# A change to a kernel

A Trainium2 kernel in raw Bass. Each change is traced through the code before it is run; then its result is given, and at the end why.

## The inputs

From the reference program:

~~~python
kernel_name = 'mk_xattn_ffn_d1_seqx_r8_f1d4cc'
~~~

The reference program's inputs, by name, type and shape:

~~~text
x: float32 [16, 64, 512]
ctx_4096: float32 [16, 64, 512]
fside_Bx32xSxS2_0: float32 [16, 32, 64, 64]
mask_BxSxS2_bk0: bool [16, 64, 64]
L0_xattn_Wq: float32 [512, 4096]
L0_xattn_Wk: float32 [512, 4096]
L0_xattn_Wv: float32 [512, 4096]
L0_xattn_Wo: float32 [4096, 512]
L0_ffn_base_W: float32 [512, 512]
L0_ffn_base_b: float32 [512]
L0_ffn_router_W: float32 [15, 512]
L0_ffn_router_b: float32 [15]
L0_ffn_A: float32 [8, 16, 512]
L0_ffn_B: float32 [8, 512, 16]
L0_ffn_expert_map: int32 [15]
~~~

## The kernel

This version passes the check below. Parts that the changes do not touch are left out, as marked.

~~~python
from contextlib import ExitStack
import concourse.bass as bass
from concourse import mybir
F32 = mybir.dt.float32
F32R = mybir.dt.float32r
U32 = mybir.dt.uint32
U8 = mybir.dt.uint8
I32 = mybir.dt.int32
ALU = mybir.AluOpType
ACT = mybir.ActivationFunctionType
AX = mybir.AxisListType
P = 128
B, S, D, H, DH = 16, 64, 512, 32, 128
T = B * S
NT = T // P
DC = D // P
HALF = T // 2
NH = T // HALF
GH = 4
G = H // GH
GD = GH * DH
NB = B // 2
E, R, NR = 8, 16, 15
ER = E * R
ARW = 256
SCALE = float(DH) ** -0.5
LORA_SCALE = 2.0
EPS = 1e-5
NEG = -1e30
OPENING = []
for i in range(NT + 2):
    if i < NT:
# ... lines 33 to 45 stand in the diff
    ctx_d = ctx_in.rearrange("(a c) s d -> (c s) a d", c=2)
    out_d = out.rearrange("(a c) s d -> (c s) a d", c=2)
    wq_d = Wq.rearrange("(c p) n -> p c n", p=P)
    wk_d = Wk.rearrange("(c p) n -> p c n", p=P)
    wv_d = Wv.rearrange("(c p) n -> c p n", p=P)
# ... lines 51 to 56 left out
    with ExitStack() as stack:
        def sb(name, shape, dt=F32):
            return stack.enter_context(nc.sbuf_tensor(name, shape, dt))
        def bank(name):
            return stack.enter_context(nc.psum_tensor(name, [P, 512], F32))
        def sem(name):
            return stack.enter_context(nc.semaphore(name))
        xT_hi = sb("xT_hi", [P, DC, T], F32R)
        xT_lo = sb("xT_lo", [P, DC, T], F32R)
        cT_hi = sb("cT_hi", [P, DC * T], F32R)
        cT_lo = sb("cT_lo", [P, DC * T], F32R)
        wq_hi = sb("wq_hi", [P, DC, DH], F32R)
        wq_lo = sb("wq_lo", [P, DC, DH], F32R)
        wk_hi = sb("wk_hi", [P, DC, DH], F32R)
        wk_lo = sb("wk_lo", [P, DC, DH], F32R)
        wv_hi = sb("wv_hi", [P, DC, GD], F32R)
        wv_lo = sb("wv_lo", [P, DC, GD], F32R)
        wo_hi = sb("wo_hi", [P, 2, D], F32R)
        wo_lo = sb("wo_lo", [P, 2, D], F32R)
        oT_hi = sb("oT_hi", [P, 2, T], F32R)
        oT_lo = sb("oT_lo", [P, 2, T], F32R)
# ... lines 78 to 80 left out
        wo_raw = sb("wo_raw", [P, 2, D])
        bw_raw = sb("bw_raw", [P, DC, D])
# ... lines 83 to 87 left out
        qT = sb("qT", [P, T])
        kT = sb("kT", [P, T])
        bias = sb("bias", [P, NB, S])
# ... lines 91 to 99 left out
        ident = sb("ident", [P, P])
        xn = sb("xn", [P, 2, D])
# ... lines 102 to 107 left out
        bb = sb("bb", [P, D])
        rb = sb("rb", [P, NR])
# ... lines 110 to 143 stand in the diff
        stored = sem("stored")
        made0, made, mask_made, msk, sel_made = sem("made0"), sem("made"), sem("mask_made"), sem("msk"), sem("sel_made")
        warmed = sem("warmed")
        ln_step, ve_made, rstd_made, xn_made = sem("ln_step"), sem("ve_made"), sem("rstd_made"), sem("xn_made")
        turned, turned_hi, turned_lo = sem("turned"), sem("turned_hi"), sem("turned_lo")
        wq_h, wq_l, wk_h, wk_l = sem("wq_h"), sem("wq_l"), sem("wk_h"), sem("wk_l")
        wv_h, wv_l, wo_h, wo_l = sem("wv_h"), sem("wv_l"), sem("wo_h"), sem("wo_l")
        proj_full, proj_free = sem("proj_full"), sem("proj_free")
        bias_made, s_full, s_read = sem("bias_made"), sem("s_full"), sem("s_read")
        sm_step, sub_made, exp_made, p_made = sem("sm_step"), sem("sub_made"), sem("exp_made"), sem("p_made")
        t_full, t_lower, t_upper = sem("t_full"), sem("t_lower"), sem("t_upper")
# ... lines 155 to 164 stand in the diff
        def turn_of(step):
# ... lines 166 to 172 stand in the diff
                c = 2 * (n - DC)
                return (ar[part][:, c:c + 2, 0:ER + NR],
                        src[:, :].rearrange("p (c n) -> p c n", c=2)[:, :, 0:ER + NR])
            return bt[part], src[:, :]
        @block.sync
        def _(sp):
# ... lines 179 to 182 left out
            def load_bias(h):
                for f in range(2):
                    for i in range(2):
                        sp.dma_start(bias[64 * f:64 * f + 64, i::2, :],
                                     bias_d[f, i, bass.ds(h, 1)].rearrange("o q j k -> (o q) j k")
# ... lines 188 to 197 stand in the diff
                for i in range(2):
                    sp.dma_start(mask8[64 * f:64 * f + 64, i::2, :], mask_d[f, i]).then_inc(ld_mask, 16)
# ... lines 200 to 244 left out
        def _(pool):
# ... lines 246 to 269 left out
            for t in range(NT):
                rstd_of(NT + t)
                pool.wait_ge(xn_made, NT + t + 1)
# ... lines 273 to 280 stand in the diff
                act.wait_ge(proj_full, e + 1)
                nc.scalar.copy(dst, src).then_inc(proj_free, 1)
            def split_q(h):
                act.wait_ge(ld_wq, (h + 1) * 16)
                nc.scalar.copy(wq_hi[:, :, :], wq_raw[:, :, :]).then_inc(wq_h, 1)
            def split_k(h):
                act.wait_ge(ld_wk, (h + 1) * 16)
                nc.scalar.copy(wk_hi[:, :, :], wk_raw[:, :, :]).then_inc(wk_h, 1)
# ... lines 289 to 317 stand in the diff
                    base = g * PG + (P0 + 2 * NH * s)
                    act.wait_ge(sub_made, h + 1)
                    nc.scalar.activation(pr[:, :, :], sc[:, :, :], ACT.Exp).then_inc(exp_made, 1)
# ... lines 321 to 334 stand in the diff
                    if has_next(last, s, 2):
                        split_q(h + 2)
# ... lines 337 to 343 stand in the diff
                        project_out(base, 2, kT)
# ... lines 345 to 353 stand in the diff
            group(0)
# ... lines 355 to 371 stand in the diff
                nc.vector.tensor_tensor(dst, src, hi.bitcast(F32), ALU.subtract).then_inc(done, 1)
            def split_q(h):
                dve.wait_ge(wq_h, h + 1)
                lower(wq_lo[:, :, :], wq_raw[:, :, :], wq_hi[:, :, :], wq_l)
            def split_k(h):
                dve.wait_ge(wk_h, h + 1)
                lower(wk_lo[:, :, :], wk_raw[:, :, :], wk_hi[:, :, :], wk_l)
            def stats(n, t):
                b = n % 2
                nc.vector.bn_stats(st[:, b, :], y[:, t, :]).then_inc(ln_step, 1)
                dve.wait_ge(ln_step, 2 * n + 1)
                nc.vector.bn_aggr(mv[:, b, :], st[:, b, :]).then_inc(ln_step, 1)
                dve.wait_ge(ln_step, 2 * n + 2)
                nc.vector.tensor_scalar(ve[:, b:b + 1], mv[:, b, 1:2], EPS, None, ALU.add).then_inc(ve_made, 1)
            def normalise(n, t):
                b = n % 2
                dve.wait_ge(rstd_made, n + 1)
                if n >= 2:
                    dve.wait_ge(turned, turned_before(n))
                nc.vector.tensor_scalar(xn[:, b, :], y[:, t, :], mv[:, b, 0:1], rstd[:, b:b + 1],
                                        ALU.subtract, ALU.mult).then_inc(xn_made, 1)
# ... lines 393 to 421 stand in the diff
                    split_k(0)
            dve.wait_ge(ld_mask, 64)
            nc.vector.tensor_scalar(madd[:, :, :], mask8[:, :, :], -NEG, NEG, ALU.mult, ALU.add).then_inc(mask_made, 1)
            nc.vector.tensor_reduce(some[:, :], mask8[:, :, :], AX.X, ALU.max).then_inc(msk, 1)
            dve.wait_ge(ld_small, 48)
            nc.vector.tensor_copy(mapf[:, :], mapi[:, :]).then_inc(msk, 1)
# ... lines 428 to 435 stand in the diff
                    step = h * 4
                    dve.wait_ge(s_full, h + 1)
# ... lines 438 to 442 left out
                    nc.vector.tensor_reduce(mx[:, :], sc[:, :, :], AX.X, ALU.max).then_inc(sm_step, 1)
                    dve.wait_ge(sm_step, step + 1)
# ... lines 445 to 450 stand in the diff
                    nc.vector.reciprocal(rs[:, :], sm[:, :]).then_inc(sm_step, 1)
                    dve.wait_ge(sm_step, step + 3)
                    nc.vector.tensor_tensor(rs[:, :], rs[:, :], some[:, :], ALU.mult).then_inc(sm_step, 1)
                    dve.wait_ge(sm_step, step + 4)
# ... lines 455 to 474 stand in the diff
                    if has_next(last, s, 2):
                        split_q(h + 2)
# ... lines 477 to 572 stand in the diff
                mm.then_inc(turned, 1)
            WQ, WK = (wq_hi, wq_lo), (wk_hi, wk_lo)
# ... lines 575 to 613 stand in the diff
                        for b in [b for b in range(B) if b // 2 % 2 == half]:
                            blk = 2 * (b // 4) + b % 2
                            mm = nc.tensor.matmul(pS[64 * half:64 * half + 64, blk * S:(blk + 1) * S],
                                                  qT[:, b * S:(b + 1) * S], kT[:, b * S:(b + 1) * S],
                                                  start=True, stop=True)
                    mm.then_inc(s_full, 1)
                    if has_next(last, s, 1):
                        pe.wait_ge(wq_l, h + 2)
# ... lines 622 to 628 stand in the diff
                                                 pr[:, 2 * j:2 * j + 2, :].rearrange("p a k -> p (a k)"), ident[:, :])
                    mm.then_inc(t_full, 1)
                    if has_next(last, s, 1):
                        pe.wait_ge(wk_l, h + 2)
                        for half in range(NH):
                            project(base + (NH + half), half, WK, CT, half)
                    if s % 2 == 0 and not (first and s == 0):
# ... lines 636 to 645 stand in the diff
                        pe.wait_ge(o_lo, h * 2)
                    if s == 0:
                        pe.wait_ge(proj_free, g * PG + P0)
                        if first:
                            pe.wait_ge(made, 2)
                    for i in range(NH):
                        for q in range(NT // 2):
                            t = i * (NT // 2) + q
                            mm = nc.tensor.matmul(pO[i][:, q * P:(q + 1) * P], v[:, t, s * DH:(s + 1) * DH],
                                                  pT[:, t, :], start=True, stop=True)
                        mm.then_inc(o_full, 1)
# ... lines 657 to 670 stand in the diff
                            mm = nc.tensor.transpose(dst[:, o * P:(o + 1) * P], bw_raw[:, o, n * P:(n + 1) * P],
                                                     ident[:, :])
                    elif n < NFW - 1:
                        for i in range(2):
                            c = 2 * (n - DC) + i
                            nc.tensor.transpose(dst[:, i * ARW:i * ARW + ER], a_raw[:, c * P:(c + 1) * P],
                                                ident[:, :])
                            mm = nc.tensor.transpose(dst[:, i * ARW + ER:i * ARW + ER + NR],
                                                     r_raw[:, c * P:(c + 1) * P], ident[0:NR, 0:NR])
                    else:
                        for o in range(DC):
                            mm = nc.tensor.transpose(dst[:, o * P:(o + 1) * P], b_raw[:, o, :], ident[:, :])
                    mm.then_inc(fw_full, 1)
            group(0, first=True)
# ... lines 685 to 727 stand in the diff
def kernel(**inputs):
# ... lines 729 to 742 left out
~~~

## The check

Each version is built for the chip and then run in the instruction-level simulator with its race detector on. The run must end, and the outputs must be finite and agree with the reference within bounds. A version can fail by a data race, a semaphore race, a deadlock, NaN or inf, wrong values, a read of memory that it has not written, or a refusal by the build. The simulator fills memory that was never written with NaN and refuses most reads of bytes that still belong to an earlier tile.

## Change 1, to the kernel above

~~~diff
--- before.py
+++ after.py
@@ -33,13 +33,16 @@
         OPENING.append(("ctx", i))
     if i >= 2:
         OPENING.append(("x", i - 2))
-    if 1 <= i <= NT:
+    if 1 <= i < NT:
         OPENING.append(("v", i - 1))
-TURNED = [step for step in OPENING if step[0] != "v"]
-V0 = NT
-P0 = V0 + 2 * NH
+OPENING += [("k", 0), ("k", 1), ("q", 0), ("q", 1), ("v", NT - 1)]
+TURNED = [step for step in OPENING if step[0] in ("ctx", "x")]
+PROJECTED = [step for step in OPENING if step not in TURNED]
+P0 = len(PROJECTED)
 PG = GH * 2 * NH + NT
 NFW = DC + DC // 2 + 1
+NRB = NT // 2
+RB = 11
 def xattn_ffn(nc, x, ctx_in, bias_in, mask_in, Wq, Wk, Wv, Wo, base_W, base_b, router_W, router_b,
               A_in, B_in, emap, out):
     x_d = x.rearrange("(a c) s d -> (c s) a d", c=2)
@@ -110,34 +113,39 @@
         mapi = sb("mapi", [P, NR], I32)
         mapf = sb("mapf", [P, NR])
         onehot = sb("onehot", [P, E, NR])
-        lg = sb("lg", [P, NR])
-        top = sb("top", [P, 8])
-        nmax = sb("nmax", [P, 1])
-        ex = sb("ex", [P, NR])
-        esum = sb("esum", [P, 1])
-        rsum = sb("rsum", [P, 1])
-        left = sb("left", [P, NR])
-        kept = sb("kept", [P, NR])
-        ew = sb("ew", [P, E, NR])
-        we = sb("we", [P, E])
-        wn = sb("wn", [P, E])
-        hw = sb("hw", [P, ER])
-        hwT_hi = sb("hwT_hi", [P, P], F32R)
-        hwT_lo = sb("hwT_lo", [P, P], F32R)
+        lg = sb("lg", [P, NT, NR])
+        lmax = sb("lmax", [P, NT])
+        top = sb("top", [P, NT, 8])
+        ex = sb("ex", [P, NT, NR])
+        esum = sb("esum", [P, NT])
+        rsum = sb("rsum", [P, NT])
+        left = sb("left", [P, NT, NR])
+        kept = sb("kept", [P, NT, NR])
+        ew = sb("ew", [P, NRB, E, NR])
+        we = sb("we", [P, NT, E])
+        wn = sb("wn", [P, NT, E])
+        hw = sb("hw", [P, NT, ER])
+        hwT_hi = sb("hwT_hi", [P, 2, P], F32R)
+        hwT_lo = sb("hwT_lo", [P, 2, P], F32R)
         pP = [bank("pP0"), bank("pP1")]
         pY = [bank("pY0"), bank("pY1")]
         pS = bank("pS")
         pT_ = bank("pT_")
         pO = [bank("pO0"), bank("pO1")]
         pTurn = [pT_, pS, pO[0], pO[1]]
-        fw = [t[:, 0:DC * D].rearrange("p (c n) -> p c n", c=DC) for t in (cT_hi, cT_lo)]
-        ar = [t[:, DC * D:DC * D + DC * ARW].rearrange("p (c n) -> p c n", c=DC) for t in (cT_hi, cT_lo)]
-        bt = [t[:, DC * D + DC * ARW:DC * D + DC * ARW + D] for t in (cT_hi, cT_lo)]
+        pG = [pO[0], pO[1], pY[0], pY[1]]
+        pF = [pP[0], pP[1], pO[0]]
+        fw = (wv_hi, wv_lo)
+        last_oT = [t[:, 0:2 * T].rearrange("p (i t) -> p i t", i=2) for t in (cT_hi, cT_lo)]
+        ar = [t[:, 2 * T:2 * T + DC * ARW].rearrange("p (c n) -> p c n", c=DC) for t in (cT_hi, cT_lo)]
+        bt = [t[:, 2 * T + DC * ARW:2 * T + DC * ARW + D] for t in (cT_hi, cT_lo)]
+        last_wo = [[w[:, :, :].rearrange("p c n -> p (c n)") for w in pair]
+                   for pair in ((wq_hi, wk_hi), (wq_lo, wk_lo))]
         cTh = cT_hi[:, :].rearrange("p (c t) -> p c t", c=DC)
         cTl = cT_lo[:, :].rearrange("p (c t) -> p c t", c=DC)
-        ld_ctx = [sem(f"ld_ctx{i}") for i in range(4)]
-        ld_x = [sem(f"ld_x{i}") for i in range(4)]
-        ld_wv0 = sem("ld_wv0")
+        ld_ctx = [sem(f"ld_ctx{i}") for i in range(NT)]
+        ld_x = [sem(f"ld_x{i}") for i in range(NT)]
+        ld_wv0 = [sem(f"ld_wv0_{c}") for c in range(DC)]
         ld_wq, ld_wk, ld_wv, ld_wo = sem("ld_wq"), sem("ld_wk"), sem("ld_wv"), sem("ld_wo")
         ld_bias = sem("ld_bias")
         ld_mask, ld_small, ld_ffn = sem("ld_mask"), sem("ld_small"), sem("ld_ffn")
@@ -155,10 +163,10 @@
         o_full, o_hi, o_lo = sem("o_full"), sem("o_hi"), sem("o_lo")
         y_full, y_added = sem("y_full"), sem("y_added")
         fw_full, fw_hi, fw_lo = sem("fw_full"), sem("fw_hi"), sem("fw_lo")
-        g_full, r_step, nmax_made, ex_made, hw_made = (sem("g_full"), sem("r_step"), sem("nmax_made"),
-                                                       sem("ex_made"), sem("hw_made"))
+        g_full, r_step, lg_made, ex_made, hw_made = (sem("g_full"), sem("r_step"), sem("lg_made"),
+                                                     sem("ex_made"), sem("hw_made"))
         hwT_full, hwT_h, hwT_l = sem("hwT_full"), sem("hwT_h"), sem("hwT_l")
-        yb_made, f_full, out_made, wn_made = sem("yb_made"), sem("f_full"), sem("out_made"), sem("wn_made")
+        yb_made, f_full, out_made = sem("yb_made"), sem("f_full"), sem("out_made")
         block = stack.enter_context(nc.Block())
         def has_next(last, s, ahead):
             return not last or s + ahead < GH
@@ -166,7 +174,7 @@
             n = TURNED.index(step)
             return n, pTurn[(0 if step[0] == "ctx" else 2) + step[1] % 2]
         def ffn_weight(n, part):
-            src = pP[n % 2]
+            src = (pY if n < DC else pP)[n % 2]
             if n < DC:
                 return fw[part][:, n, :], src[:, :]
             if n < DC + DC // 2:
@@ -188,10 +196,11 @@
                                      ).then_inc(ld_bias, 16)
             def load_wo(pair):
                 sp.dma_start(wo_raw[:, :, :], wo_d[:, bass.ds(2 * pair, 2), :]).then_inc(ld_wo, 16)
-            for i in range(4):
-                sp.dma_start(v[:, 2 * i:2 * i + 2, :], ctx_d[:, 2 * i:2 * i + 2, :]).then_inc(ld_ctx[i], 16)
-                if i == 0:
-                    sp.dma_start(bw_raw[:, :, :], wv_d[:, :, 0:GD].rearrange("c p n -> p c n")).then_inc(ld_wv0, 16)
+            for t in range(NT):
+                sp.dma_start(v[:, t, :], ctx_d[:, t, :]).then_inc(ld_ctx[t], 16)
+                if t == 0:
+                    for c in range(DC):
+                        sp.dma_start(bw_raw[:, c, :], wv_d[c, :, 0:GD]).then_inc(ld_wv0[c], 16)
             load_qk(0)
             load_k(0)
             for f in range(2):
@@ -273,8 +282,8 @@
                 nc.gpsimd.tensor_tensor(y[:, t, :], y[:, t, :], bb[:, :], ALU.add).then_inc(yb_made, 1)
         @block.scalar
         def _(act):
-            for i in range(4):
-                act.dma_start(y[:, 2 * i:2 * i + 2, :], x_d[:, 2 * i:2 * i + 2, :]).then_inc(ld_x[i], 16)
+            for t in range(NT):
+                act.dma_start(y[:, t, :], x_d[:, t, :]).then_inc(ld_x[t], 16)
             act.wait_ge(made0, 2)
             nc.scalar.activation(warm[:, :], mhalf[:, :], ACT.Exp).then_inc(warmed, 1)
             def copy_out(e, dst, src):
@@ -289,29 +298,38 @@
             def project_out(base, half, dst):
                 e = base + half
                 copy_out(e, dst[:, half % 2 * HALF:half % 2 * HALF + HALF], pP[half % 2][:, :])
-            act.wait_ge(ld_wv0, 16)
-            for c in range(DC):
-                nc.scalar.copy(wv_hi[:, c, :], bw_raw[:, c, :]).then_inc(wv_h, 1)
             for step in OPENING:
-                kind, t = step
-                if kind == "v":
-                    copy_out(t, v[:, t, :], pP[t % 2][:, :])
+                kind, i = step
+                if step in PROJECTED:
+                    e = PROJECTED.index(step)
+                    cols = slice(i * HALF, (i + 1) * HALF)
+                    dst = v[:, i, :] if kind == "v" else (qT if kind == "q" else kT)[:, cols]
+                    copy_out(e, dst, pP[e % 2][:, :])
+                    if step == ("k", 1):
+                        split_k(1)
+                    if step == ("q", 1):
+                        split_q(1)
                     continue
                 n, src = turn_of(step)
                 dst = xT_hi if kind == "x" else cTh
                 act.wait_ge(turned, n + 1)
-                nc.scalar.copy(dst[:, :, t * P:(t + 1) * P], src[:, :].rearrange("p (c t) -> p c t", c=DC)
+                nc.scalar.copy(dst[:, :, i * P:(i + 1) * P], src[:, :].rearrange("p (c t) -> p c t", c=DC)
                                ).then_inc(turned_hi, 1)
+                if step == ("ctx", 0):
+                    for c in range(DC):
+                        act.wait_ge(ld_wv0[c], 16)
+                        nc.scalar.copy(wv_hi[:, c, :], bw_raw[:, c, :]).then_inc(wv_h, 1)
                 if step == ("ctx", 4):
                     split_q(0)
                 if step == ("ctx", 6):
                     split_k(0)
-            project_out(V0, 0, qT)
-            project_out(V0, 1, qT)
-            split_q(1)
-            project_out(V0, 2, kT)
-            project_out(V0, 3, kT)
-            split_k(1)
+            def split_ffn(n):
+                act.wait_ge(fw_full, n + 1)
+                dst, src = ffn_weight(n, 0)
+                if n == NFW - 1:
+                    nc.scalar.mul(dst, src, LORA_SCALE).then_inc(fw_hi, 1)
+                else:
+                    nc.scalar.copy(dst, src).then_inc(fw_hi, 1)
             def group(g, last=False):
                 for s in range(GH):
                     h = g * GH + s
@@ -321,14 +339,6 @@
                     if has_next(last, s, 1):
                         project_out(base, 0, qT)
                         project_out(base, 1, qT)
-                    elif last:
-                        for n in range(NFW):
-                            act.wait_ge(fw_full, n + 1)
-                            dst, src = ffn_weight(n, 0)
-                            if n == NFW - 1:
-                                nc.scalar.mul(dst, src, LORA_SCALE).then_inc(fw_hi, 1)
-                            else:
-                                nc.scalar.copy(dst, src).then_inc(fw_hi, 1)
                     act.wait_ge(t_full, h + 1)
                     nc.scalar.copy(pT[0:64, :, 0:64], pT_[0:64, :].rearrange("p (j q) -> p j q", q=64)
                                    ).then_inc(t_lower, 1)
@@ -337,7 +347,7 @@
                     if not last:
                         act.wait_ge(ld_wv, g * 64 + 16 * (s + 1))
                         nc.scalar.copy(wv_hi[:, s, :], wv_raw[:, :]).then_inc(wv_h, 1)
-                    if s % 2:
+                    if s % 2 and has_next(last, s, 1):
                         act.wait_ge(ld_wo, g * 32 + 16 * (s // 2 + 1))
                         nc.scalar.copy(wo_hi[:, :, :], wo_raw[:, :, :]).then_inc(wo_h, 1)
                     if has_next(last, s, 1):
@@ -345,9 +355,21 @@
                         project_out(base, 3, kT)
                     if has_next(last, s, 2):
                         split_k(h + 2)
+                    if last and s == 1:
+                        for n in range(DC):
+                            split_ffn(n)
+                    if last and s == 2:
+                        act.wait_ge(ld_wo, 16 * (H // 2))
+                        for i in range(2):
+                            ins = nc.scalar.copy(last_wo[0][i], wo_raw[:, i, :])
+                        ins.then_inc(wo_h, 1)
+                    if last and s == 3:
+                        for n in range(DC, NFW):
+                            split_ffn(n)
+                    hi = last_oT[0] if last and s >= 2 else oT_hi
                     for i in range(NH):
                         act.wait_ge(o_full, h * 2 + (i + 1))
-                        nc.scalar.copy(oT_hi[:, s % 2, i * HALF:(i + 1) * HALF], pO[i][:, :]).then_inc(o_hi, 1)
+                        nc.scalar.copy(hi[:, s % 2, i * HALF:(i + 1) * HALF], pO[i][:, :]).then_inc(o_hi, 1)
                     if s == GH - 1 and not last:
                         for t in range(NT):
                             copy_out(g * PG + (P0 + GH * 2 * NH + t), v[:, t, :], pP[t % 2][:, :])
@@ -355,17 +377,17 @@
             with act.Fori(1, G - 1) as g:
                 group(g)
             group(G - 1, last=True)
-            for t in range(NT + 1):
-                if t < NT:
-                    act.wait_ge(turned, 2 * NT + t + 1)
-                    nc.scalar.copy(xT_hi[:, :, t * P:(t + 1) * P],
-                                   pTurn[t % 2][:, :].rearrange("p (c t) -> p c t", c=DC)).then_inc(turned_hi, 1)
-                if t >= 1:
-                    act.wait_ge(nmax_made, t)
-                    nc.scalar.activation(ex[:, :], lg[:, :], ACT.Exp, bias=nmax[:, 0:1],
-                                         accum_out=esum[:, 0:1]).then_inc(ex_made, 1)
-                    act.wait_ge(hwT_full, t)
-                    nc.scalar.copy(hwT_hi[:, :], pO[1][:, 0:P]).then_inc(hwT_h, 1)
+            for t in range(NT):
+                act.wait_ge(turned, 2 * NT + t + 1)
+                nc.scalar.copy(xT_hi[:, :, t * P:(t + 1) * P],
+                               pTurn[t % 2][:, :].rearrange("p (c t) -> p c t", c=DC)).then_inc(turned_hi, 1)
+            for k in range(NT // NRB):
+                act.wait_ge(lg_made, k + 1)
+                tiles = slice(k * NRB, (k + 1) * NRB)
+                nc.scalar.activation(ex[:, tiles, :], lg[:, tiles, :], ACT.Exp).then_inc(ex_made, 1)
+            for t in range(NT):
+                act.wait_ge(hwT_full, t + 1)
+                nc.scalar.copy(hwT_hi[:, t % 2, :], pTurn[t % 2][:, 0:P]).then_inc(hwT_h, 1)
         @block.vector
         def _(dve):
             def lower(dst, src, hi, done):
@@ -393,29 +415,30 @@
             def turned_before(n):
                 m = n - 2
                 return (TURNED.index(("x", m)) if m < NT else NT + m) + 1
-            dve.wait_ge(ld_x[0], 16)
-            stats(0, 0)
-            stats(1, 1)
-            normalise(0, 0)
-            dve.wait_ge(ld_wv0, 16)
-            for c in range(DC):
-                dve.wait_ge(wv_h, c + 1)
-                lower(wv_lo[:, c, :], bw_raw[:, c, :], wv_hi[:, c, :], wv_l)
+            def prepare(t):
+                dve.wait_ge(ld_x[t], 16)
+                stats(t, t)
             for step in OPENING:
-                kind, t = step
-                if kind == "v":
-                    if t + 2 < NT:
-                        if t % 2 == 0:
-                            dve.wait_ge(ld_x[t // 2 + 1], 16)
-                        stats(t + 2, t + 2)
-                    if t + 1 < NT:
-                        normalise(t + 1, t + 1)
+                kind, i = step
+                if step in PROJECTED:
+                    if kind == "v":
+                        if i + 2 < NT:
+                            prepare(i + 2)
+                        if i + 1 < NT:
+                            normalise(i + 1, i + 1)
                     continue
                 n, src = turn_of(step)
                 hi, lo = (xT_hi, xT_lo) if kind == "x" else (cTh, cTl)
                 dve.wait_ge(turned_hi, n + 1)
-                lower(lo[:, :, t * P:(t + 1) * P], src[:, :].rearrange("p (c t) -> p c t", c=DC),
-                      hi[:, :, t * P:(t + 1) * P], turned_lo)
+                lower(lo[:, :, i * P:(i + 1) * P], src[:, :].rearrange("p (c t) -> p c t", c=DC),
+                      hi[:, :, i * P:(i + 1) * P], turned_lo)
+                if step == ("ctx", 0):
+                    for c in range(DC):
+                        dve.wait_ge(wv_h, c + 1)
+                        lower(wv_lo[:, c, :], bw_raw[:, c, :], wv_hi[:, c, :], wv_l)
+                    prepare(0)
+                    prepare(1)
+                    normalise(0, 0)
                 if step == ("ctx", 4):
                     split_q(0)
                 if step == ("ctx", 6):
@@ -428,8 +451,21 @@
             dve.wait_ge(msk, 2)
             for e in range(E):
                 nc.vector.tensor_scalar(onehot[:, e, :], mapf[:, :], float(e), None, ALU.is_equal).then_inc(sel_made, 1)
+            split_k(1)
             split_q(1)
-            split_k(1)
+            def split_ffn(n):
+                dve.wait_ge(fw_hi, n + 1)
+                dst, src = ffn_weight(n, 1)
+                hi, _ = ffn_weight(n, 0)
+                if n == NFW - 1:
+                    nc.vector.scalar_tensor_tensor(out=dst, in0=src, scalar=LORA_SCALE, in1=hi.bitcast(F32),
+                                                   op0=ALU.mult, op1=ALU.subtract).then_inc(fw_lo, 1)
+                else:
+                    lower(dst, src, hi, fw_lo)
+            def add_tile(pair, t):
+                dve.wait_ge(y_full, pair * NT + (t + 1))
+                nc.vector.tensor_tensor(y[:, t, :], y[:, t, :], pY[t % 2][:, :], ALU.add).then_inc(y_added, 1)
+            last_pair = H // 2 - 1
             def group(g, first=False, last=False):
                 for s in range(GH):
                     h = g * GH + s
@@ -445,6 +481,9 @@
                     nc.vector.tensor_tensor(sc[:, :, :], sc[:, :, :],
                                             mx[:, :].unsqueeze(2).to_broadcast([P, NB, S]),
                                             ALU.subtract).then_inc(sub_made, 1)
+                    if last and s == 3:
+                        for t in (4, 5):
+                            add_tile(last_pair - 1, t)
                     dve.wait_ge(exp_made, h + 1)
                     nc.vector.tensor_reduce(sm[:, :], pr[:, :, :], AX.X, ALU.add).then_inc(sm_step, 1)
                     dve.wait_ge(sm_step, step + 2)
@@ -455,20 +494,9 @@
                     nc.vector.tensor_tensor(pr[:, :, :], pr[:, :, :],
                                             rs[:, :].unsqueeze(2).to_broadcast([P, NB, S]),
                                             ALU.mult).then_inc(p_made, 1)
-                    if last and s == GH - 1:
-                        for part in range(2):
-                            for c in range(DC):
-                                nc.vector.memset(ar[part][:, c, ER + NR:ARW].bitcast(U32), 0).then_inc(sel_made, 1)
-                        for n in range(NFW):
-                            dve.wait_ge(fw_hi, n + 1)
-                            dst, src = ffn_weight(n, 1)
-                            hi, _ = ffn_weight(n, 0)
-                            if n == NFW - 1:
-                                nc.vector.scalar_tensor_tensor(out=dst, in0=src, scalar=LORA_SCALE,
-                                                               in1=hi.bitcast(F32), op0=ALU.mult,
-                                                               op1=ALU.subtract).then_inc(fw_lo, 1)
-                            else:
-                                lower(dst, src, hi, fw_lo)
+                    if last and s == 3:
+                        for t in (6, 7):
+                            add_tile(last_pair - 1, t)
                     dve.wait_ge(t_full, h + 1)
                     nc.vector.tensor_copy(pT[64:128, :, 64:128], pT_[64:128, :].rearrange("p (j q) -> p j q", q=64)
                                           ).then_inc(t_upper, 1)
@@ -477,96 +505,125 @@
                     if not last:
                         dve.wait_ge(wv_h, g * GH + (GH + s + 1))
                         lower(wv_lo[:, s, :], wv_raw[:, :], wv_hi[:, s, :], wv_l)
-                    if s % 2:
+                    if s % 2 and has_next(last, s, 1):
                         dve.wait_ge(wo_h, g * 2 + (s // 2 + 1))
                         lower(wo_lo[:, :, :], wo_raw[:, :, :], wo_hi[:, :, :], wo_l)
                     if has_next(last, s, 2):
                         split_k(h + 2)
                     if s % 2 == 0 and not (first and s == 0):
-                        add_y(g * 2 + (s // 2 - 1))
+                        for t in range(4 if last and s == 2 else NT):
+                            add_tile(g * 2 + (s // 2 - 1), t)
+                    if last and s == 1:
+                        for n in range(DC):
+                            split_ffn(n)
+                    if last and s == 2:
+                        dve.wait_ge(wo_h, last_pair + 1)
+                        for i in range(2):
+                            ins = nc.vector.tensor_tensor(last_wo[1][i], wo_raw[:, i, :], last_wo[0][i].bitcast(F32),
+                                                          ALU.subtract)
+                        ins.then_inc(wo_l, 1)
+                    if last and s == 3:
+                        for n in range(DC, NFW):
+                            split_ffn(n)
+                    hi, lo = last_oT if last and s >= 2 else (oT_hi, oT_lo)
                     for i in range(NH):
+                        cols = slice(i * HALF, (i + 1) * HALF)
                         dve.wait_ge(o_hi, h * 2 + (i + 1))
-                        lower(oT_lo[:, s % 2, i * HALF:(i + 1) * HALF], pO[i][:, :],
-                              oT_hi[:, s % 2, i * HALF:(i + 1) * HALF], o_lo)
-            def add_tile(pair, t):
-                dve.wait_ge(y_full, pair * NT + (t + 1))
-                nc.vector.tensor_tensor(y[:, t, :], y[:, t, :], pY[t % 2][:, :], ALU.add).then_inc(y_added, 1)
-            def add_y(pair):
-                for t in range(NT):
-                    add_tile(pair, t)
+                        lower(lo[:, s % 2, cols], pO[i][:, :], hi[:, s % 2, cols], o_lo)
             group(0, first=True)
             with dve.Fori(1, G - 1) as g:
                 group(g)
             group(G - 1, last=True)
-            last_pair = H // 2 - 1
-            dve.wait_ge(sel_made, E + 2 * DC)
+            dve.wait_ge(sel_made, E)
+            for part in range(2):
+                ins = nc.vector.memset(ar[part][:, :, ER + NR:ARW].bitcast(U32), 0)
+            ins.then_inc(sel_made, 1)
             def chain(ins, n):
                 ins.then_inc(r_step, 1)
                 dve.wait_ge(r_step, n + 1)
-            def route(t):
-                n = 8 * t
-                dve.wait_ge(g_full, t + 1)
-                chain(nc.vector.tensor_tensor(lg[:, :], pO[0][:, ER:ER + NR], rb[:, :], ALU.add), n)
-                chain(nc.vector.max(top[:, :], lg[:, :]), n + 1)
-                nc.vector.tensor_scalar(nmax[:, :], top[:, 0:1], -1.0, None, ALU.mult).then_inc(nmax_made, 1)
-                dve.wait_ge(ex_made, t + 1)
-                chain(nc.vector.max(top[:, :], ex[:, :]), n + 2)
-                chain(nc.vector.match_replace(left[:, :], top[:, :], ex[:, :], -1.0), n + 3)
-                chain(nc.vector.scalar_tensor_tensor(out=kept[:, :], in0=left[:, :], scalar=0.0, in1=ex[:, :],
-                                                     op0=ALU.is_lt, op1=ALU.mult), n + 4)
-                nc.vector.tensor_tensor(ew[:, :, :], onehot[:, :, :],
-                                        kept[:, :].unsqueeze(1).to_broadcast([P, E, NR]), ALU.mult
-                                        ).then_inc(r_step, 1)
-                chain(nc.vector.reciprocal(rsum[:, :], esum[:, :]), n + 6)
-                chain(nc.vector.tensor_reduce(we[:, :], ew[:, :, :], AX.X, ALU.add), n + 7)
-                nc.vector.tensor_scalar(wn[:, :], we[:, :], rsum[:, 0:1], None, ALU.mult).then_inc(wn_made, 1)
-                dve.wait_ge(wn_made, t + 1)
-                nc.vector.tensor_tensor(hw[:, :].rearrange("p (e r) -> p e r", e=E),
-                                        pO[0][:, 0:ER].rearrange("p (e r) -> p e r", e=E),
-                                        wn[:, :].unsqueeze(2).to_broadcast([P, E, R]), ALU.mult
-                                        ).then_inc(hw_made, 1)
-            def turn_lo(t):
-                dve.wait_ge(turned_hi, 2 * NT + t + 1)
-                lower(xT_lo[:, :, t * P:(t + 1) * P], pTurn[t % 2][:, :].rearrange("p (c t) -> p c t", c=DC),
-                      xT_hi[:, :, t * P:(t + 1) * P], turned_lo)
-            def finish(t):
-                dve.wait_ge(hwT_h, t + 1)
-                lower(hwT_lo[:, :], pO[1][:, 0:P], hwT_hi[:, :], hwT_l)
-            def give(t):
-                dve.wait_ge(f_full, t + 1)
-                dve.wait_ge(yb_made, t + 1)
-                nc.vector.tensor_tensor(y[:, t, :], y[:, t, :], pP[t % 2][:, :], ALU.add).then_inc(out_made, 1)
+            def two(bank_):
+                return bank_[:, :].rearrange("p (t n) -> p t n", t=2)
+            def route(k):
+                n = k * RB
+                tiles = slice(k * NRB, (k + 1) * NRB)
+                dve.wait_ge(g_full, (k + 1) * NRB)
+                for i in (2 * k, 2 * k + 1):
+                    ins = nc.vector.tensor_tensor(lg[:, 2 * i:2 * i + 2, :], two(pG[i])[:, :, ER:ER + NR],
+                                                  rb[:, :].unsqueeze(1).to_broadcast([P, 2, NR]), ALU.add)
+                    chain(ins, n + i - 2 * k)
+                chain(nc.vector.tensor_reduce(lmax[:, tiles], lg[:, tiles, :], AX.X, ALU.max), n + 2)
+                nc.vector.tensor_tensor(lg[:, tiles, :], lg[:, tiles, :],
+                                        lmax[:, tiles].unsqueeze(2).to_broadcast([P, NRB, NR]), ALU.subtract
+                                        ).then_inc(lg_made, 1)
+                dve.wait_ge(ex_made, k + 1)
+                chain(nc.vector.tensor_reduce(esum[:, tiles], ex[:, tiles, :], AX.X, ALU.add), n + 3)
+                for t in range(k * NRB, (k + 1) * NRB):
+                    ins = nc.vector.max(top[:, t, :], ex[:, t, :])
+                chain(ins, n + 4)
+                nc.vector.reciprocal(rsum[:, tiles], esum[:, tiles]).then_inc(r_step, 1)
+                for t in range(k * NRB, (k + 1) * NRB):
+                    ins = nc.vector.match_replace(left[:, t, :], top[:, t, :], ex[:, t, :], -1.0)
+                chain(ins, n + 6)
+                chain(nc.vector.scalar_tensor_tensor(out=kept[:, tiles, :], in0=left[:, tiles, :], scalar=0.0,
+                                                     in1=ex[:, tiles, :], op0=ALU.is_lt, op1=ALU.mult), n + 7)
+                chain(nc.vector.tensor_tensor(ew[:, :, :, :], onehot[:, :, :].unsqueeze(1).to_broadcast([P, NRB, E, NR]),
+                                              kept[:, tiles, :].unsqueeze(2).to_broadcast([P, NRB, E, NR]),
+                                              ALU.mult), n + 8)
+                chain(nc.vector.tensor_reduce(we[:, tiles, :], ew[:, :, :, :], AX.X, ALU.add), n + 9)
+                chain(nc.vector.tensor_tensor(wn[:, tiles, :], we[:, tiles, :],
+                                              rsum[:, tiles].unsqueeze(2).to_broadcast([P, NRB, E]), ALU.mult), n + 10)
+                for t in range(k * NRB, (k + 1) * NRB):
+                    nc.vector.tensor_tensor(hw[:, t, :].rearrange("p (e r) -> p e r", e=E),
+                                            two(pG[t // 2])[:, t % 2, 0:ER].rearrange("p (e r) -> p e r", e=E),
+                                            wn[:, t, :].unsqueeze(2).to_broadcast([P, E, R]), ALU.mult
+                                            ).then_inc(hw_made, 1)
             for t in range(NT + 2):
                 if t < NT:
                     add_tile(last_pair, t)
                     dve.wait_ge(y_added, last_pair * NT + t + 1)
                     stats(NT + t, t)
-                    normalise(NT + t, t)
-                    turn_lo(t)
                 if 1 <= t <= NT:
-                    route(t - 1)
-                    finish(t - 1)
+                    normalise(NT + t - 1, t - 1)
                 if t >= 2:
-                    give(t - 2)
+                    dve.wait_ge(turned_hi, 2 * NT + t - 1)
+                    cols = slice((t - 2) * P, (t - 1) * P)
+                    lower(xT_lo[:, :, cols], pTurn[t % 2][:, :].rearrange("p (c t) -> p c t", c=DC),
+                          xT_hi[:, :, cols], turned_lo)
+            for k in range(NT // NRB):
+                route(k)
+            for t in range(NT + 1):
+                if t < NT:
+                    dve.wait_ge(hwT_h, t + 1)
+                    lower(hwT_lo[:, t % 2, :], pTurn[t % 2][:, 0:P], hwT_hi[:, t % 2, :], hwT_l)
+                if t >= 1:
+                    dve.wait_ge(f_full, t)
+                    dve.wait_ge(yb_made, t)
+                    nc.vector.tensor_tensor(y[:, t - 1, :], y[:, t - 1, :], pF[(t - 1) % 3][:, :], ALU.add
+                                            ).then_inc(out_made, 1)
         @block.tensor
         def _(pe):
             def product(bank_, pairs, first=True, last=True):
-                terms = [(a[i], b[j]) for i, j in ((0, 0), (1, 0), (0, 1)) for a, b in pairs]
+                terms = [(a[i], b[j]) for a, b in pairs for i, j in ((0, 0), (1, 0), (0, 1))]
                 for n, (a, b) in enumerate(terms):
                     mm = nc.tensor.matmul(bank_, a, b, start=first and n == 0, stop=last and n == len(terms) - 1)
                 return mm
-            def project(e, n, w, xt, half):
+            def bank_free(e):
                 if not isinstance(e, int) or e >= 2:
                     pe.wait_ge(proj_free, e - 1)
+            def project(e, n, w, xt, half):
+                bank_free(e)
                 cols = slice(half * HALF, (half + 1) * HALF)
-                product(pP[n % 2][:, :], [((w[0][:, c, :], w[1][:, c, :]), (xt[0][:, c, cols], xt[1][:, c, cols]))
-                                          for c in range(DC)]).then_inc(proj_full, 1)
-            def v_tile(e, t):
-                if not isinstance(e, int) or e >= 2:
-                    pe.wait_ge(proj_free, e - 1)
+                product(pP[n][:, :], [((w[0][:, c, :], w[1][:, c, :]), (xt[0][:, c, cols], xt[1][:, c, cols]))
+                                      for c in range(DC)]).then_inc(proj_full, 1)
+            def v_tile(e, n, t, opening=False):
+                bank_free(e)
                 cols = slice(t * P, (t + 1) * P)
-                product(pP[t % 2][:, :], [((cTh[:, c, cols], cTl[:, c, cols]), (wv_hi[:, c, :], wv_lo[:, c, :]))
-                                          for c in range(DC)]).then_inc(proj_full, 1)
+                for c in range(DC):
+                    if opening:
+                        pe.wait_ge(wv_l, c + 1)
+                    mm = product(pP[n][:, :], [((cTh[:, c, cols], cTl[:, c, cols]), (wv_hi[:, c, :], wv_lo[:, c, :]))],
+                                 first=c == 0, last=c == DC - 1)
+                mm.then_inc(proj_full, 1)
             def turn(n, src, dst):
                 for c in range(DC):
                     mm = nc.tensor.transpose(dst[:, c * P:(c + 1) * P], src[:, c * P:(c + 1) * P], ident[:, :])
@@ -575,39 +632,50 @@
             XT, CT = (xT_hi, xT_lo), (cTh, cTl)
             pe.wait_ge(made, 1)
             for step in OPENING:
-                kind, t = step
+                kind, i = step
                 if kind == "v":
-                    pe.wait_ge(turned_lo, TURNED.index(("ctx", t)) + 1)
-                    pe.wait_ge(wv_l, DC)
-                    v_tile(t, t)
+                    pe.wait_ge(turned_lo, TURNED.index(("ctx", i)) + 1)
+                    e = PROJECTED.index(step)
+                    v_tile(e, e % 2, i, opening=i == 0)
+                    continue
+                if kind in ("q", "k"):
+                    tile = ("x" if kind == "q" else "ctx", (i + 1) * (NT // 2) - 1)
+                    pe.wait_ge(turned_lo, TURNED.index(tile) + 1)
+                    pe.wait_ge(wq_l if kind == "q" else wk_l, 1)
+                    e = PROJECTED.index(step)
+                    project(e, e % 2, *((WQ, XT) if kind == "q" else (WK, CT)), i)
                     continue
                 n, dst = turn_of(step)
-                if t >= 2:
-                    pe.wait_ge(turned_lo, TURNED.index((kind, t - 2)) + 1)
+                if i >= 2:
+                    pe.wait_ge(turned_lo, TURNED.index((kind, i - 2)) + 1)
                 if kind == "ctx":
-                    if t % 2 == 0:
-                        pe.wait_ge(ld_ctx[t // 2], 16)
-                    turn(n, v[:, t, :], dst)
+                    pe.wait_ge(ld_ctx[i], 16)
+                    turn(n, v[:, i, :], dst)
                 else:
-                    pe.wait_ge(xn_made, t + 1)
-                    turn(n, xn[:, t % 2, :], dst)
-            pe.wait_ge(turned_lo, 2 * NT)
-            pe.wait_ge(wq_l, 1)
-            for half in range(NH):
-                project(V0 + half, half, WQ, XT, half)
-            pe.wait_ge(wk_l, 1)
-            for half in range(NH):
-                project(V0 + NH + half, half, WK, CT, half)
-            def times_wo(pair, t):
+                    pe.wait_ge(xn_made, i + 1)
+                    turn(n, xn[:, i % 2, :], dst)
+            last_pair = H // 2 - 1
+            def wo_terms(pair, t, i):
                 cols = slice(t * P, (t + 1) * P)
-                product(pY[t % 2][:, :], [((oT_hi[:, i, cols], oT_lo[:, i, cols]), (wo_hi[:, i, :], wo_lo[:, i, :]))
-                                          for i in range(2)]).then_inc(y_full, 1)
+                if isinstance(pair, int) and pair == last_pair:
+                    return ([o[:, i, cols] for o in last_oT], [w[i] for w in last_wo])
+                return ((oT_hi[:, i, cols], oT_lo[:, i, cols]), (wo_hi[:, i, :], wo_lo[:, i, :]))
+            def times_wo(pair, t, heads=(0, 1)):
+                mm = product(pY[t % 2][:, :], [wo_terms(pair, t, i) for i in heads],
+                             first=heads[0] == 0, last=heads[-1] == 1)
+                if heads[-1] == 1:
+                    mm.then_inc(y_full, 1)
+            def pair_times_wo(pair, tiles, free_at_first=False):
+                for t in tiles:
+                    if not (free_at_first and t < 2):
+                        pe.wait_ge(y_added, pair * NT + (t - 1))
+                    times_wo(pair, t)
             def group(g, first=False, last=False):
                 for s in range(GH):
                     h = g * GH + s
                     base = g * PG + (P0 + 2 * NH * s)
                     if s == 0:
-                        pe.wait_ge(proj_free, P0 if first else g * PG + (P0 - NT))
+                        pe.wait_ge(proj_free, P0 - 1 if first else g * PG + (P0 - NT))
                     else:
                         pe.wait_ge(proj_free, base)
                     for half in range(2):
@@ -622,7 +690,7 @@
                         for half in range(NH):
                             project(base + half, half, WQ, XT, half)
                     elif last:
-                        ffn_weights()
+                        pair_times_wo(last_pair - 1, range(4, NT))
                     pe.wait_ge(p_made, h + 1)
                     for j in range(NB // 2):
                         mm = nc.tensor.transpose(pT_[:, j * P:(j + 1) * P],
@@ -636,10 +704,12 @@
                         pair = g * 2 + (s // 2 - 1)
                         pe.wait_ge(wo_l, pair + 1)
                         pe.wait_ge(o_lo, h * 2)
-                        for t in range(NT):
-                            if not (first and s == 2 and t < 2):
-                                pe.wait_ge(y_added, pair * NT + (t - 1))
-                            times_wo(pair, t)
+                        pair_times_wo(pair, range(4 if last and s == 2 else NT), first and s == 2)
+                    if last and s == 1:
+                        pe.wait_ge(y_added, (last_pair - 1) * NT)
+                        ffn_weights(0, DC)
+                    if last and s == 3:
+                        ffn_weights(DC, NFW)
                     pe.wait_ge(t_lower, h + 1)
                     pe.wait_ge(t_upper, h + 1)
                     if not (first and s == 0):
@@ -657,14 +727,14 @@
                     if s == GH - 1 and not last:
                         pe.wait_ge(wv_l, g * GH + 2 * GH)
                         for t in range(NT):
-                            v_tile(g * PG + (P0 + GH * 2 * NH + t), t)
-            def ffn_weights():
+                            v_tile(g * PG + (P0 + GH * 2 * NH + t), t % 2, t)
+            def ffn_weights(begin, end):
                 pe.wait_ge(ld_ffn, 16 * (3 + DC))
-                for n in range(NFW):
-                    dst = pP[n % 2]
-                    if n >= 2:
+                for n in range(begin, end):
+                    dst = (pY if n < DC else pP)[n % 2]
+                    if n >= begin + 2:
                         pe.wait_ge(fw_lo, n - 1)
-                    else:
+                    elif n >= DC:
                         pe.wait_ge(proj_free, P0 + (G - 1) * PG + 3 * 2 * NH)
                     if n < DC:
                         for o in range(DC):
@@ -685,43 +755,61 @@
             with pe.Fori(1, G - 1) as g:
                 group(g)
             group(G - 1, last=True)
-            last_pair = H // 2 - 1
-            def last_wo(t):
+            def turn_last(t):
+                pe.wait_ge(xn_made, NT + t + 1)
+                if t >= 2:
+                    pe.wait_ge(turned_lo, 2 * NT + t - 1)
+                turn(2 * NT + t, xn[:, t % 2, :], pTurn[t % 2])
+            def xt_parts(t):
+                cols = slice(t * P, (t + 1) * P)
+                return [(xT_hi[:, c, cols], xT_lo[:, c, cols]) for c in range(DC)]
+            def h_and_logits(t):
+                pe.wait_ge(turned_lo, 2 * NT + t + 1)
+                if t == 0:
+                    pe.wait_ge(fw_lo, NFW)
+                    pe.wait_ge(sel_made, E + 1)
+                product(pG[t // 2][:, t % 2 * ARW:(t % 2 + 1) * ARW],
+                        [(xt, (ar[0][:, c, :], ar[1][:, c, :])) for c, xt in enumerate(xt_parts(t))]
+                        ).then_inc(g_full, 1)
+            def base(t):
+                if t >= 3:
+                    pe.wait_ge(out_made, t - 2)
+                product(pF[t % 3][:, :], [(xt, (fw[0][:, c, :], fw[1][:, c, :])) for c, xt in enumerate(xt_parts(t))],
+                        last=False)
+            def turn_hw(t):
+                pe.wait_ge(hw_made, t + 1)
+                if t >= 2:
+                    pe.wait_ge(hwT_l, t - 1)
+                nc.tensor.transpose(pTurn[t % 2][:, 0:P], hw[:, t, :], ident[:, :]).then_inc(hwT_full, 1)
+            def lora(t):
+                pe.wait_ge(hwT_l, t + 1)
+                product(pF[t % 3][:, :], [((hwT_hi[:, t % 2, :], hwT_lo[:, t % 2, :]), bt)], first=False
+                        ).then_inc(f_full, 1)
+            for t in range(2):
                 pe.wait_ge(y_added, last_pair * NT + t - 1)
-                times_wo(last_pair, t)
-            def lora(t):
-                pe.wait_ge(hw_made, t + 1)
-                nc.tensor.transpose(pO[1][:, 0:P], hw[:, :], ident[:, :]).then_inc(hwT_full, 1)
-                pe.wait_ge(hwT_l, t + 1)
-                product(pP[t % 2][:, :], [((hwT_hi[:, :], hwT_lo[:, :]), bt)], first=False).then_inc(f_full, 1)
-            pe.wait_ge(wo_l, last_pair + 1)
+                if t == 0:
+                    pe.wait_ge(wo_l, last_pair + 1)
+                times_wo(last_pair, t, heads=(0,))
             pe.wait_ge(o_lo, 2 * H)
-            for t in range(NT + 1):
-                if t == 0:
-                    for i in range(3):
-                        last_wo(i)
-                elif t + 2 < NT:
-                    last_wo(t + 2)
-                if t < NT:
-                    cols = slice(t * P, (t + 1) * P)
-                    pe.wait_ge(xn_made, NT + t + 1)
-                    if t >= 2:
-                        pe.wait_ge(turned_lo, 2 * NT + t - 1)
-                    turn(2 * NT + t, xn[:, t % 2, :], pTurn[t % 2])
-                if t >= 1:
-                    lora(t - 1)
-                if t < NT:
-                    pe.wait_ge(turned_lo, 2 * NT + t + 1)
-                    if t == 0:
-                        pe.wait_ge(fw_lo, NFW)
-                        pe.wait_ge(sel_made, E + 2 * DC)
-                    xt = [(xT_hi[:, c, cols], xT_lo[:, c, cols]) for c in range(DC)]
-                    product(pO[0][:, 0:ARW], [(xt[c], (ar[0][:, c, :], ar[1][:, c, :])) for c in range(DC)]
-                            ).then_inc(g_full, 1)
-                    if t >= 2:
-                        pe.wait_ge(out_made, t - 1)
-                    product(pP[t % 2][:, :], [(xt[c], (fw[0][:, c, :], fw[1][:, c, :])) for c in range(DC)],
-                            last=False)
+            for t in range(2):
+                times_wo(last_pair, t, heads=(1,))
+            for i in range(2, NT + 5):
+                if i < NT:
+                    pair_times_wo(last_pair, (i,))
+                if 3 <= i < NT + 3:
+                    turn_last(i - 3)
+                if i >= 5:
+                    if i == NT + 1:
+                        pe.wait_ge(y_added, (last_pair + 1) * NT)
+                    h_and_logits(i - 5)
+            base(0)
+            for t in range(NT):
+                if t + 1 < NT:
+                    base(t + 1)
+                for i in ((0, 1) if t == 0 else (t + 1,)):
+                    if i < NT:
+                        turn_hw(i)
+                lora(t)
 _INS = ["x", "ctx_4096", "fside_Bx32xSxS2_0", "mask_BxSxS2_bk0", "L0_xattn_Wq", "L0_xattn_Wk", "L0_xattn_Wv",
         "L0_xattn_Wo", "L0_ffn_base_W", "L0_ffn_base_b", "L0_ffn_router_W", "L0_ffn_router_b", "L0_ffn_A",
         "L0_ffn_B", "L0_ffn_expert_map"]
~~~

### Trace

1. The diff, in order.
 - Constants: v7 moves behind k0, k1, q0, q1 in `OPENING`; new `PROJECTED`, `NRB`, `RB`, and `P0` is now `len(PROJECTED)`.
 - Buffers: routing tiles are widened, with two slots each for `hwT_hi` and `hwT_lo`. `pG` and `pF` name banks. `fw` moves into `wv_*`, `last_oT` into `cT_*`, where `ar` and `bt` stay, and `last_wo` into `wq_*` and `wk_*`.
 - Semaphores: one load semaphore per tile or chunk; `nmax_made` and `wn_made` go, `lg_made` comes.
 - Loads: per-tile ctx and x, and wv0 by chunk.
 - Scalar, vector, tensor: reordered opening. FFN splits run at s=1 (pY) and s=3 (pP). Pair 14 is divided 4+4. Pair 15 reads the aliases. Tail has batched routing and three F banks.

2. Opening numbering. `PROJECTED` is v0..v6 (e=0..6), k0=7, k1=8, q0=9, q1=10, v7=11, so P0=12. Bank e%2 waits `proj_free >= e-1`, the copy of e-2. Group 0 scores wait P0-1=11, which covers e=7..10. Is v7 guarded? The AV product waits `proj_free >= P0`=12, and e=13 in bank 1 waits 12. PG=24 keeps parity even, so `pP[half]` still alternates.

3. Opening order. The k halves wait for ctx3 and ctx7 lowered, the q halves for x3 and x7. That also frees pT_, pS, pO0 and pO1 before group 0. Vector: after ctx0 it lowers wv chunks and runs stats 0, 1 and normalise 0; v0 gives prepare 2 and normalise 1; v5 gives prepare 7; v6 gives normalise 7, which waits for x5 turned, already in the stream. `split_k(1)` on Scalar follows the k1 copy (`proj_full >= 9`), so `wk_hi` has been read; `split_q(1)` follows q1 likewise. Vector takes the same k-then-q order.

4. Does `fw` overwrite live `wv_hi`? Its last readers are the v tiles at g=6, s=3. `split_ffn(0)` waits `fw_full >= 1`, from a transpose later on TensorE, whose matmuls complete in order by the Trainium skill's TensorE page. No `not last` split follows.

5. pY at g=7. s=0 runs pair 13. At s=1 TensorE waits `y_added >= 112`, so both banks are free; n=2,3 wait `fw_lo` 1,2. At s=2 pair 14 rewrites pY; is FFN n=2,3 read by then? TensorE waits `o_lo >= 60`, and Vector issues head 29's lowers after its `split_ffn(3)`. Scalar's read precedes each `fw_lo` through `fw_hi`.
 Cycle at s=1? Scalar and Vector split wo for pair 14 before FFN, and both reach the FFN loops before o copies. TensorE's FFN comes before its AV product, so nothing circles. The FFN loads' issue position is left out and is not guessed.

6. Pair 14's second half. At s=3 tiles 4..7 wait y_added 115, 116, 117, 118. Vector adds 0..3 at s=2, 4 and 5 before `exp_made`, 6 and 7 after `p_made`; tile 7 needs only add 5. `oT_hi` and `wo_hi` keep pair 14 because heads 30 and 31 go to `last_oT` and pair 15's weights to `last_wo`.

7. Aliases. `last_oT` is columns 0..2047, `ar` 2048..3071, `bt` 3072..3583, within 4096. Is cT still read? Head 31's k projection is TensorE's last use, and Scalar at s=2 copies both k halves (waiting `proj_full`) before writing `last_wo` and `last_oT`. Vector's lows wait `wo_h >= 16` and `o_hi`. `ar` and `bt` are written at s=3. Each `last_wo` piece is 4*128=512 columns, as D.

8. pP at s=3: n=4,5 wait for all 12 last-group copies, n=6 waits `fw_lo` 5.

9. Pair 15. Head 0 of tiles 0 and 1 waits y_added 119 and 120, pY0 and pY1 freed. Head 30's `o_lo` 62 was already awaited at h=31. Head 1 waits 64. The open accumulations sit in separate banks, so `start` clears neither.

10. Tail cycle. TensorE i=2 needs add 0; i=3 needs add 1 and xn 9 (Vector t=1); i=5 needs add 3, xn 11, lower 0; i=9 needs 128, which is add 7 at Vector t=7, whose preceding lower 4 needs turn 4 from i=7. Generally Vector's lower t-2 needs the turn at i=t+1, which needs only adds through t-1. Mean and `ve` slots: stats 10 overwrites slot 0 after normalise 8. No cycle.

11. Banks in the tail. Logits 0..3 use pO0 and pO1 after `o_lo` 64; 4..7 use pY after 128. The second tile's `start` in a bank clears bits, not data, by the Trainium skill's PSUM page, and the first tile is already finished. F tile 2 goes into pO0: are h0 and h1 still read? `turn_hw(1)` waited `hw_made >= 2` before `base(2)`. `base(3)` waits `out_made` 1, and `base(7)` waits 5, the add of tile 4.

12. hwT slots. Scalar overwrites slot 0 for t=2 after `turn_hw(2)`, issued behind `lora(0)`. `turn_hw(2)` waits `hwT_l` 1. Vector adds output 0 after lower 1, which `turn_hw(1)` feeds before `lora(0)`. It closes.

13. Route counts with k=0: logits reach 1, 2; lmax 3; esum 4; max 5; reciprocal 6; replace waits 7; kept 8; ew 9; we 10; wn 11 = RB. Max, replace and memset loops increment only on the last instruction; Vector's queue is strict FIFO by the Trainium skill, so the last completion covers earlier ones. `sel_made` reaches 8, then E+1=9, as TensorE waits. Operands have at most three free dims and one PSUM input. Subtracting the max before exp equals the old bias form, and the same eight are kept.

14. Space, in bytes per partition. xT and cT 65536; wq, wk 8192; wv 16384; wo 8192; oT 16384; `wo_raw` and `bw_raw` 12288; qT, kT 8192; bias 2048; ident 512; xn 4096; bb 2048; rb, map and onehot 660. That is 144532. Names whose declarations are left out but whose uses imply sizes: raw q, k, v 6144; v and y 32768; A, router, B about 6144; madd, mask8, sc, pr, pT 10752; statistics about 300. That makes about 200640. Routing: 480*4+32*3+256*3+1920+4096+2048=10848. The sum, near 211490, is below about 212,800 by about 1,300. It fits by this estimate, but the total cannot be fully formed.

15. Forecast: no ordering fault stands. The riskiest new access is pair 14's write to pY over the FFN transposes, closed by `pe.wait_ge(o_lo, h * 2)`. The residual risks are the thin SBUF margin and the unprinted FFN load position. A pass is expected.

Verdict before the run: it passes the check (chance of passing: 82 in 100).

### Result

The version passed the check.

## Why change 1 passed

A near version deadlocked:

~~~text
DeadlockException: Deadlock detected!
simulate(): machine quiescent with 56 timeline(s) still parked — deadlock:
  core 0 I-1829: parked on SemWait { wait: SyncWait { sync_type: semaphore, id: 176, ant_name: Some("hwT_h"), wait_mode: sem_ge_imm, wait_value: Some(1), wait_reg: None }, receive_overhead_ns: 7 }
[cut]
~~~

From that version to this one:

~~~diff
--- before.py
+++ after.py
@@ -135,4 +135,5 @@
         pTurn = [pT_, pS, pO[0], pO[1]]
         pG = [pO[0], pO[1], pY[0], pY[1]]
+        pF = [pP[0], pP[1], pO[0]]
         fw = (wv_hi, wv_lo)
         last_oT = [t[:, 0:2 * T].rearrange("p (i t) -> p i t", i=2) for t in (cT_hi, cT_lo)]
@@ -589,15 +590,14 @@
                     lower(xT_lo[:, :, cols], pTurn[t % 2][:, :].rearrange("p (c t) -> p c t", c=DC),
                           xT_hi[:, :, cols], turned_lo)
-            route(0)
+            for k in range(NT // NRB):
+                route(k)
             for t in range(NT + 1):
                 if t < NT:
                     dve.wait_ge(hwT_h, t + 1)
                     lower(hwT_lo[:, t % 2, :], pTurn[t % 2][:, 0:P], hwT_hi[:, t % 2, :], hwT_l)
-                if t == 0:
-                    route(1)
                 if t >= 1:
                     dve.wait_ge(f_full, t)
                     dve.wait_ge(yb_made, t)
-                    nc.vector.tensor_tensor(y[:, t - 1, :], y[:, t - 1, :], pP[(t - 1) % 2][:, :], ALU.add
+                    nc.vector.tensor_tensor(y[:, t - 1, :], y[:, t - 1, :], pF[(t - 1) % 3][:, :], ALU.add
                                             ).then_inc(out_made, 1)
         @block.tensor
@@ -773,7 +773,7 @@
                         ).then_inc(g_full, 1)
             def base(t):
-                if t >= 2:
-                    pe.wait_ge(out_made, t - 1)
-                product(pP[t % 2][:, :], [(xt, (fw[0][:, c, :], fw[1][:, c, :])) for c, xt in enumerate(xt_parts(t))],
+                if t >= 3:
+                    pe.wait_ge(out_made, t - 2)
+                product(pF[t % 3][:, :], [(xt, (fw[0][:, c, :], fw[1][:, c, :])) for c, xt in enumerate(xt_parts(t))],
                         last=False)
             def turn_hw(t):
@@ -784,5 +784,5 @@
             def lora(t):
                 pe.wait_ge(hwT_l, t + 1)
-                product(pP[t % 2][:, :], [((hwT_hi[:, t % 2, :], hwT_lo[:, t % 2, :]), bt)], first=False
+                product(pF[t % 3][:, :], [((hwT_hi[:, t % 2, :], hwT_lo[:, t % 2, :]), bt)], first=False
                         ).then_inc(f_full, 1)
             for t in range(2):
@@ -803,6 +803,8 @@
                         pe.wait_ge(y_added, (last_pair + 1) * NT)
                     h_and_logits(i - 5)
+            base(0)
             for t in range(NT):
-                base(t)
+                if t + 1 < NT:
+                    base(t + 1)
                 for i in ((0, 1) if t == 0 else (t + 1,)):
                     if i < NT:
~~~

The near version's tail stopped between Vector and Scalar. Scalar runs its whole exp loop first: `act.wait_ge(lg_made, k + 1)` for k=0 and 1. Only then does it wait `hwT_full` and make the copy that increments `hwT_h`. So the first `hwT_h` needs `lg_made` = 2, and each `route(k)` gives one increment.

Here Vector issues both routes in `for k in range(NT // NRB): route(k)`, ahead of `dve.wait_ge(hwT_h, t + 1)`. Route 1 needs `g_full` 8, and TensorE issues all eight `h_and_logits` before `base(0)` and `turn_hw`. `lg_made` therefore reaches 2 with nothing from the hwT stage.

The near version ran `route(0)`, then waited `hwT_h` >= 1, then called `route(1)` under `if t == 0`. Scalar needed `lg_made` 2, which `route(1)` supplies, while Vector needed `hwT_h` 1, which Scalar supplies later. The message names exactly that wait, `hwT_h` with value 1. Scalar's partner wait is not in the printed part of the message, but follows from its lines, which the near diff leaves alone.

The deciding rule comes from the code: a queue waits in its own order, so a wait must not stand ahead of work its setter needs. The pass says nothing of a chip; not run there.

The trace in hindsight. The forecast was right, but its reasons are incomplete. Step 10 tested the TensorE and Vector cycle only up to the lowering of xT. Step 12 tested the hwT slots and step 13 the `r_step` counts of one route. None set Scalar's exp loop, which needs `lg_made` 2 before any `hwT_h`, against Vector's placing of both routes. That is the order the near version broke.

Step 14 rests partly on left-out declarations; the pass settles that the build found space. Step 5 left the position of the FFN loads open; the pass settles that they complete in the simulator. Step 13 leans on FIFO order for loops that increment only on the last instruction; the simulator accepted it.

To carry over. When per-tile work is batched and two engines exchange stages, write each engine's waits in issue order and check that no wait precedes the work its setter still needs, here both `lg_made` increments before the first `hwT_h` wait.
